# A change to a kernel

A Trainium2 kernel in raw Bass. Each change is traced through the code before it is run; then its result is given, and at the end why.

## The inputs

From the reference program:

~~~python
kernel_name = 'mk_gnn_ffn_d1_gnn_r8_70e40d'
~~~

The reference program's inputs, by name, type and shape:

~~~text
x: float32 [6250, 256]
src: int32 [206250]
dst: int32 [206250]
edge_type_8: int32 [206250]
L0_gnn_weight: float32 [8, 256, 256]
L0_gnn_h_bias: float32 [256]
L0_gnn_loop_weight: float32 [256, 256]
L0_ffn_attention_mask: float32 [8, 1, 1, 512]
L0_ffn_wr: float32 [256, 1]
L0_ffn_br: float32 [1]
L0_ffn_w1: float32 [256, 1024]
L0_ffn_b1: float32 [1024]
L0_ffn_w2: float32 [1024, 256]
L0_ffn_b2: float32 [256]
~~~

## The kernel

This version passes the check below. Parts that the changes do not touch are left out, as marked.

~~~python
import math
import concourse.bass as bass
from concourse import mybir
from contextlib import ExitStack
P = 128
F32 = mybir.dt.float32
BF16 = mybir.dt.bfloat16
I32 = mybir.dt.int32
ALU = mybir.AluOpType
ACT = mybir.ActivationFunctionType
AX = mybir.AxisListType
def gnn_ffn_program(nc, x, src, dst, edge_type, rel_w, h_bias, loop_w, wr, br, w1, b1, w2, b2, out):
    N, D = x.shape
    E = src.shape[0]
    R = rel_w.shape[0]
# ... lines 16 to 18 left out
    NB = -(-N // P)
    LAST = N - (NB - 1) * P
# ... lines 21 to 23 left out
    J = 3
    EP = 128
    GE = J * EP
    WHOLE_PAIR = J * P
    PAIRS_FULL = E // WHOLE_PAIR
    SLOTS = 8
    RING = 16
    STAGES = 2
    TURNS = (2, 3)
    LAG = 2
    AHEAD = 7
    NG_FULL = E // GE
    NG = -(-E // GE)
    NGT = -(-NG // 8) * 8
    LOAD = 8
    CONSTS = 7
    GT = 5
    ROW = GT * P
    W = P // R
    KR = KC * R
    OPEN = P + W
    WAIT_CLEAR = 3
    LOOP, LOOP_TAKE, CLOSE, CLEAR, RELATION, ENTER, DEVIATE, NORM = -1, 0, 1, 2, 2, 4, 5, 6
    TURN, TURN_TAKE, UP, GELU, DOWN, LEAVE = 7, 8, 9, 10, 12, 13
    TICKS = NG + LAG + LEAVE
    def closing_group(b):
        share = (b + 1) * P / N
        if share >= 1:
            return NG - 1
# ... lines 53 to 58 stand in the diff
    SELECTED = max(1, int(0.5 * N)) - 1
    SCALE = 0.7071067811865476
    EPS = 1e-5
    FFN_STEPS = 7
    BANK = 512
    assert NB == NCH * CH and NCH % 2 == 1 and NGT <= GT * P and W * R == P
    ctx = ExitStack()
    with ctx:
        def sb(name, shape, dt=F32):
            return ctx.enter_context(nc.sbuf_tensor(name, shape, dt))
        def sem(name):
            return ctx.enter_context(nc.semaphore(name))
# ... lines 71 to 74 left out
        acc = sb("acc", [P, NB, D])
# ... lines 76 to 79 left out
        gather_rows = sb("gather_rows", [P, NGT, J], I32)
        keys = sb("keys", [P, NGT, J], BF16)
        sums = sb("sums", [P, KR, 2 * OPEN])
        closed = sb("closed", [P, KR, P])
        onehot = sb("onehot", [P, SLOTS, J, P])
        hidden = sb("hidden", [P, HC, P])
        flat = acc[:, :, :].rearrange("p b d -> p (b d)")
        def edge_area(k):
# ... lines 88 to 99 stand in the diff
        chunk_rows = [ring_rows[:, c * CH:(c + 1) * CH, :] for c in range(NCH - 1)] + [closed_rows[:, 0:CH, :]]
        loop_sb = sb("loop_sb", [P, KC, D])
        normed_x = sb("normed_x", [P, D])
        normed_x_t = sb("normed_x_t", [P, KC, P])
        x_block = sb("x_block", [P, D])
        resid = sb("resid", [P, D])
        position = sb("position", [1, NGT], I32)
        stage = sb("stage", [P, STAGES, D])
# ... lines 108 to 114 stand in the diff
        stats = sb("stats", [P, 6])
        moments = sb("moments", [P, 2])
        deviation = sb("deviation", [P, 1])
        rstd = sb("rstd", [P, 1])
        eps = sb("eps", [P, 1])
        zero = sb("zero", [P, 1])
        one = sb("one", [P, 1])
# ... lines 122 to 124 left out
        bias_b = sb("bias_b", [P, D])
        b2_b = sb("b2_b", [P, D])
# ... lines 127 to 131 left out
        one_rows = one[:, 0:1].broadcast_to([P, P])
        def areas(of):
            at = [0]
            def take(n, dt=F32):
                a = of[:, at[0]:at[0] + n]
                at[0] += n
                return a if dt is F32 else a.bitcast(dt)
            return take
        general_rows_sb, general_messages = (closed[:, h * KR // 2:(h + 1) * KR // 2, :].rearrange("p k n -> p (k n)")
                                             for h in range(2))
        early = areas(hidden[:, :, :].rearrange("p m n -> p (m n)"))
        edge_src, edge_type_i, edge_dst = (early(J, I32) for _ in range(3))
        edge_type_f, edge_dst_f, shifted = (early(J) for _ in range(3))
        of_relation = early(R)
        block_first = early(NB)
# ... lines 147 to 153 stand in the diff
        before = rt(P)
        pick_counts, digits, candidates, reached = (rt(15) for _ in range(4))
        above_count, floor_, passed, quota, real, pad_key = (rt(1) for _ in range(6))
        tied, above, key_hi, key_lo, zeros, keep = (rt(NB) for _ in range(6))
        key_i, sign_i, half_i = (rt(NB, I32) for _ in range(3))
        tie_base = rt(NB + 1)
        banks = [ctx.enter_context(nc.psum_tensor(f"bank{i}", [P, BANK], F32)) for i in range(8)]
        columns = banks[7][:, 0:P]
        pads_set = sem("pads_set")
# ... lines 163 to 169 stand in the diff
        rel_in = sem("rel_in")
        small_in = sem("small_in")
        ffn_w_in = sem("ffn_w_in")
        norm_step = sem("norm_step")
        norm_deviation = sem("norm_deviation")
        norm_scaled = sem("norm_scaled")
# ... lines 176 to 178 left out
        acc_ready = sem("acc_ready")
# ... lines 180 to 182 left out
        bounds_set = sem("bounds_set")
# ... lines 184 to 187 left out
        src_f_ready = sem("src_f_ready")
        index_step = sem("index_step")
        keys_flat = sem("keys_flat")
# ... lines 191 to 193 left out
        bad_ready = sem("bad_ready")
        bad_total = sem("bad_total")
        row_step = sem("row_step")
# ... lines 197 to 238 left out
        full_tiles = NG_FULL // P
        rest = NG_FULL - full_tiles * P
        last_first = (NCH - 1) * CH
        last_whole = (N - last_first * P) // CH
        last_rest = N - last_first * P - last_whole * CH
        block = ctx.enter_context(nc.Block())
        @block.sync
        def _(sp):
            sp.wait_ge(pads_set, 1)
            sp.dma_start(src_s[:, 0:full_tiles, :], src[0:full_tiles * P * GE].rearrange("(t p e) -> p t e", p=P, e=GE)).then_inc(src_in, 16)
# ... lines 249 to 254 stand in the diff
                sp.wait_ge(norm_pool_ready, c + 1)
# ... lines 256 to 263 stand in the diff
                         allow_slow_non_contiguous=True).then_inc(small_in, 16)
            for k in range(KC):
                sp.dma_start(rel_sb[:, k, :].rearrange("p (r o) -> p r o", r=R),
                             rel_w[:, k * P:(k + 1) * P, :].rearrange("r p o -> p r o")).then_inc(rel_in, 16)
            sp.dma_start(w1_sb[:, :, :], w1.rearrange("(k p) h -> p k h", p=P)).then_inc(ffn_w_in, 16)
            sp.dma_start(w2_sb[:, :, :], w2.rearrange("(m p) d -> p m d", p=P)).then_inc(ffn_w_in, 16)
# ... lines 270 to 272 left out
            sp.wait_ge(stored, 16 * NCH)
            sp.dma_start(normed_x[:, :], table_blocks[0]).then_inc(normed_x_in, 16)
            sp.dma_start(x_block[:, :], x_blocks[0]).then_inc(x_block_in, 16)
            def keep_residual(b):
                sp.wait_ge(resid_ready, b + 1)
                sp.dma_start(residual_blocks[b], resid[:, :]).then_inc(resid_stored, 16)
            for b in range(1, NB):
                sp.wait_ge(loop_turned, b)
                sp.dma_start(normed_x[:, :], table_blocks[b]).then_inc(normed_x_in, 16)
                sp.wait_ge(agg_taken, b + 1)
                if b < NB - 1:
                    sp.dma_start(x_block[:, :], x_blocks[b]).then_inc(x_block_in, 16)
                else:
                    sp.dma_start(x_block[0:LAST, :], x[(NB - 1) * P:N, :]).then_inc(x_block_in, 16)
                keep_residual(b - 1)
            keep_residual(NB - 1)
            sp.wait_ge(summed, NG)
            sp.wait_ge(agg_ready, NB + 1)
            sp.wait_ge(resid_stored, 16 * NB)
            for c in range(NCH):
                sp.dma_start(chunk_rows[c], residual_chunks[c]).then_inc(resid_in[c], 16)
            for q in range(NB // 4):
                sp.wait_ge(output_ready, 4 * q + 4)
                sp.dma_start(out[4 * q * P:4 * (q + 1) * P, :].rearrange("(b p) d -> p b d", p=P),
                             acc[:, 4 * q:4 * q + 4, :]).then_inc(written, 16)
            sp.wait_ge(output_ready, NB)
            sp.dma_start(out[(NB - 1) * P:N, :], acc[0:LAST, NB - 1, :]).then_inc(written, 16)
            sp.wait_ge(written, 16 * (NB // 4 + 1))
        @block.gpsimd
        def _(pool):
            nc.gpsimd.memset(src_s[:, GT - 1, :], 0).then_inc(pads_set, 1)
# ... lines 304 to 307 left out
                pool.dma_start(chunk_rows[c], x_chunks[c]).then_inc(x_in[c], 16)
            pool.wait_ge(node_pad_set, 1)
            pool.dma_start(closed_rows[0:last_whole, 0:CH, :],
                           x[last_first * P:last_first * P + last_whole * CH, :].rearrange("(p v) d -> p v d", v=CH)).then_inc(x_last_in, 16)
            pool.dma_start(closed_rows[last_whole:last_whole + 1, 0:last_rest, :],
                           x[N - last_rest:N, :].rearrange("(p v) d -> p v d", p=1)).then_inc(x_last_in, 16)
# ... lines 314 to 324 stand in the diff
            nc.gpsimd.memset(one[:, :], 1.0).then_inc(consts, 1)
            nc.gpsimd.iota(iota0[:, :], [[1, P]], base=0, channel_multiplier=0,
                           allow_small_or_imprecise_dtypes=True).then_inc(consts, 1)
            nc.gpsimd.iota(part[:, :], [[0, 1]], base=0, channel_multiplier=1,
                           allow_small_or_imprecise_dtypes=True).then_inc(consts, 1)
            nc.gpsimd.iota(block_first[:, :], [[P, NB]], base=0, channel_multiplier=0,
                           allow_small_or_imprecise_dtypes=True).then_inc(consts, 1)
# ... lines 332 to 337 stand in the diff
                pool.wait_ge(norm_scaled, 2 * c + 2)
                pool.sem_inc(pool_carrier, 1)
                for v in range(ACT_TILES, CH):
# ... lines 341 to 354 stand in the diff
                    pool.wait_ge(summed, g - RING + 1)
                for j in range(J):
                    pool.indirect_dma_start(messages[0:EP, g % RING, j * D:(j + 1) * D], None, table,
                                            bass.IndirectOffsetOnAxis(ap=gather_rows[0:EP, g, j:j + 1], axis=0)).then_inc(gathered[g % RING], 16)
            pool.wait_ge(stored, 16 * NCH)
            pool.wait_ge(slab_taken, GT)
            pool.sem_inc(pool_carrier, 1)
# ... lines 362 to 365 left out
            def general_load(g, whole):
                for to, a in ((edge_src, src), (edge_type_i, edge_type), (edge_dst, dst)):
                    for first, n, parts in (((0, J, P),) if whole else ((0, (E - g * WHOLE_PAIR) // P, P),
                                                                       ((E - g * WHOLE_PAIR) // P, 1, (E - g * WHOLE_PAIR) % P))):
                        if n == 0 or parts == 0:
                            continue
                        piece = a[0:PAIRS_FULL * WHOLE_PAIR].rearrange("(g j p) -> g p j", p=P, j=J)[g] if whole else \
                            a[g * WHOLE_PAIR + first * P:g * WHOLE_PAIR + first * P + n * parts].rearrange("(j p) -> p j", p=parts)
                        pool.dma_start(to[0:parts, first:first + n], piece,
# ... lines 375 to 380 left out
            with pool.If(flag > 0):
                pool.sem_inc(general_added, 1)
                with pool.Fori(0, PAIRS_FULL) as g:
                    pool.wait_ge(general_added, g * NB + 1)
                    pool.sem_inc(pool_carrier, 1)
                    general_load(g, True)
                    pool.wait_ge(general_in, 48 * (g + 1))
                    pool.sem_inc(pool_carrier, 1)
# ... lines 389 to 398 left out
            for g in range(RING, NG):
                gather(g)
        @block.scalar
        def _(act):
            for s in (ffn_norm_t, ffn_gelu, slot_cleared):
                act.sem_inc(s, 1)
# ... lines 405 to 407 left out
            def norm_chunk(c):
                act.wait_ge(norm_scaled, 2 * c + 2)
                act.sem_inc(wait_carrier, 1)
                for v in range(ACT_TILES):
                    last = nc.scalar.activation(chunk_rows[c][:, v, :], chunk_rows[c][:, v, :], ACT.Identity,
                                                bias=chunk_shift[:, c, v:v + 1], scale=chunk_rstd[:, c, v:v + 1])
                last.then_inc(norm_ready, 1)
            def take_tables(kind):
                for n in range(kind * GT, (kind + 1) * GT):
                    k, t = n // GT, n % GT
                    to = (gather_rows, keys)[k]
                    width = min(P, NGT - t * P)
                    act.wait_ge(slab_turned, n + 1)
                    nc.scalar.activation(to[0:EP, t * P:t * P + width, :].rearrange("p g j -> p j g"),
                                         banks[n % 2][0:EP, 0:J * P].rearrange("p (j g) -> p j g", j=J)[:, :, 0:width],
                                         ACT.Copy).then_inc(slab_taken, 1)
            act.wait_ge(consts, CONSTS)
            deviate_chunk(0)
            for c in range(NCH):
                if c + 1 < NCH:
                    deviate_chunk(c + 1)
# ... lines 429 to 434 stand in the diff
                nc.scalar.activation(stage[:, g % STAGES, :], banks[g % STAGES][:, 0:D], ACT.Copy).then_inc(staged, 1)
            def close(b):
                act.wait_ge(carried, b + 1)
                act.wait_ge(agg_ready, b + 1)
                nc.scalar.activation(closed[:, :, :], sums[:, :, (b & 1) * OPEN:(b & 1) * OPEN + P], ACT.Copy).then_inc(closed_ready, 1)
            def clear(b):
                act.wait_ge(closed_ready, b + 1)
                nc.scalar.activation(sums[:, :, (b & 1) * OPEN:(b & 1) * OPEN + OPEN],
                                     zero[:, 0:1].unsqueeze(1).broadcast_to([P, KR, OPEN]), ACT.Copy).then_inc(slot_cleared, 1)
            def loop_take(b):
                act.wait_ge(loop_turned, b + 1)
                act.wait_ge(agg_ready, b + 1)
                nc.scalar.activation(normed_x_t[:, :, :].rearrange("p k n -> p (k n)"), banks[4][:, 0:D],
                                     ACT.Copy).then_inc(loop_t_ready, 1)
# ... lines 449 to 451 left out
            def ffn_turn_take(b):
                act.wait_ge(ffn_turned, b + 2)
                act.wait_ge(ffn_up, b + 1)
                nc.scalar.activation(normed_t[:, :, :].rearrange("p k n -> p (k n)"), banks[4][:, 0:D],
                                     ACT.Copy).then_inc(ffn_norm_t, 1)
            def ffn_activate(b, half):
                if half == 0:
                    act.wait_ge(ffn_up, b + 2)
                    act.wait_ge(ffn_down, b + 1)
                for m in range(half * HC // 2, (half + 1) * HC // 2):
                    last = nc.scalar.activation(hidden[:, m, :], banks[5 + m // 4][:, m % 4 * P:(m % 4 + 1) * P],
# ... lines 463 to 471 stand in the diff
                if g - CLOSE in closing:
                    close(closing[g - CLOSE])
                if g - CLEAR in closing:
                    clear(closing[g - CLEAR])
                if g - DEVIATE in closing:
# ... lines 477 to 485 left out
        def _(pe):
            for s in (ffn_turned, ffn_up, ffn_down, agg_ready):
                pe.sem_inc(s, 1)
            pe.wait_ge(consts, CONSTS)
            def turn_tables(k):
                slab = (src_f, key_s)[k]
                pe.wait_ge((src_f_ready, keys_flat)[k], 1)
                for t in range(GT):
                    n = k * GT + t
                    if n > 1:
                        pe.wait_ge(slab_taken, n - 1)
                    for j in range(J):
# ... lines 498 to 509 stand in the diff
            pe.wait_ge(tables_ready, 1)
            def general_pair(g):
                for j in range(J):
                    n = J * g + j
                    pe.wait_ge(general_rows, 16 * J * (g + 1))
                    pe.wait_ge(general_message, n + 1)
                    for k in range(KC):
                        last = nc.tensor.transpose(banks[5][:, k * P:(k + 1) * P],
                                                   general_rows_sb[:, j * D + k * P:j * D + (k + 1) * P], ident[:, :])
                    last.then_inc(general_turned, 1)
                    pe.wait_ge(general_t, n + 1)
                    for q in range(4):
                        for k in range(KC):
                            last = nc.tensor.matmul(banks[q][:, :], normed_t[:, k, :], rel_sb[:, k, q * BANK:(q + 1) * BANK],
                                                    start=(k == 0), stop=(k == KC - 1))
                    last.then_inc(general_products, 1)
                pe.wait_ge(general_message, J * g + J + 1)
                pe.sem_inc(wait_carrier, 1)
                with pe.Fori(0, NB) as b:
                    n = g * NB + b
                    pe.wait_ge(general_onehot, n + 1)
                    for j in range(J):
                        last = nc.tensor.matmul(banks[4][:, 0:D], onehot[:, SLOTS - 1, j, :], general_messages[:, j * D:(j + 1) * D],
                                                start=(j == 0), stop=(j == J - 1))
                    last.then_inc(general_summed, 1)
# ... lines 535 to 539 left out
            def sum_group(g):
# ... lines 541 to 544 left out
                for j in range(J):
                    last = nc.tensor.matmul(banks[g % STAGES][:, 0:D], onehot[0:EP, g % SLOTS, j, :],
                                            messages[0:EP, slot, j * D:(j + 1) * D], start=(j == 0), stop=(j == J - 1))
                last.then_inc(summed, 1)
            def turn_group(g):
# ... lines 550 to 552 left out
                for k in range(KC):
                    last = nc.tensor.transpose(banks[TURNS[g % 2]][:, k * P:(k + 1) * P],
                                               stage[:, g % STAGES, k * P:(k + 1) * P], ident[:, :])
                last.then_inc(turned, 1)
            def loop_turn(b):
                pe.wait_ge(normed_x_in, 16 * b + 16)
                pe.wait_ge(ffn_norm_t, b + 1)
                for k in range(KC):
                    last = nc.tensor.transpose(banks[4][:, k * P:(k + 1) * P], normed_x[:, k * P:(k + 1) * P], ident[:, :])
                last.then_inc(loop_turned, 1)
            def relation_products(b, k):
# ... lines 564 to 569 left out
                for r in range(R):
                    nc.tensor.matmul(banks[4][:, 0:D], closed[:, k * R + r, :], rel_sb[:, k, r * D:(r + 1) * D],
                                     start=(k == 0 and r == 0), stop=False)
                last = nc.tensor.matmul(banks[4][:, 0:D], normed_x_t[:, k, :], loop_sb[:, k, :],
                                        start=False, stop=(k == KC - 1))
                if k == KC - 1:
                    last.then_inc(agg_ready, 1)
            def ffn_turn(b):
                pe.wait_ge(ffn_norm, b + 1)
                for k in range(KC):
                    last = nc.tensor.transpose(banks[4][:, k * P:(k + 1) * P], normed[:, k * P:(k + 1) * P], ident[:, :])
                last.then_inc(ffn_turned, 1)
            def ffn_first(b, first=0, past=HC):
                if b == 0 and first == 0:
                    pe.wait_ge(ffn_w_in, 32)
                if first == 0:
                    pe.wait_ge(ffn_norm_t, b + 2)
                    pe.wait_ge(ffn_done, 2 * b + 1)
                for m in range(first, past):
                    for k in range(KC):
                        last = nc.tensor.matmul(banks[5 + m // 4][:, m % 4 * P:(m % 4 + 1) * P],
                                                w1_sb[:, k, m * P:(m + 1) * P], normed_t[:, k, :],
                                                start=(k == 0), stop=(k == KC - 1))
                if past == HC:
                    last.then_inc(ffn_up, 1)
            def ffn_second(b, first=0, past=HC):
                if first == 0:
                    pe.wait_ge(ffn_gelu, b + 2)
                for m in range(first, past):
                    last = nc.tensor.matmul(banks[5][:, 0:D], hidden[:, m, :], w2_sb[:, m, :],
                                            start=(m == 0), stop=(m == HC - 1))
                if past == HC:
                    last.then_inc(ffn_down, 1)
            for g in range(TICKS):
                if LAG <= g < NG + LAG:
                    turn_group(g - LAG)
                if g < NG:
# ... lines 607 to 618 left out
            for r in range(8):
# ... lines 620 to 624 left out
                nc.tensor.matmul(banks[0][:, 0:15], one_rows, pick_counts[:, :], start=True, stop=True).then_inc(counts_out, 1)
            pe.wait_ge(counts_in, 9)
            nc.tensor.matmul(banks[0][:, 0:1], one_rows, above_count[:, :], start=True, stop=True)
            nc.tensor.matmul(banks[1][:, 0:NB], one_rows, tied[:, :], start=True, stop=True)
            nc.tensor.matmul(banks[2][:, 0:NB], before[:, :], tied[:, :], start=True, stop=True).then_inc(counts_out, 1)
        @block.vector
        def _(dve):
            V = nc.vector
            count = {}
            for s in (agg_taken, ffn_done):
                dve.sem_inc(s, 1)
            def link(s, ins):
                count[s.name] = count.get(s.name, 0) + 1
                ins.then_inc(s, 1)
                dve.wait_ge(s, count[s.name])
            def moments_of(c):
# ... lines 641 to 643 left out
                dve.sem_inc(wait_carrier, 1)
                for v in range(CH):
                    V.bn_aggr(chunk_moments[:, c, v, :], chunk_stats[:, c, v, :]).then_inc(norm_step, 1)
            def factors_of(c):
                dve.wait_ge(norm_deviation, c + 1)
                V.reciprocal(chunk_rstd[:, c, :], chunk_deviation[:, c, :]).then_inc(norm_scaled, 1)
                dve.wait_ge(norm_scaled, 2 * c + 1)
                V.scalar_tensor_tensor(chunk_shift[:, c, :], chunk_moments[:, c, :, 0], -1.0, chunk_rstd[:, c, :], ALU.mult, ALU.mult).then_inc(norm_scaled, 1)
            def index(ins):
# ... lines 653 to 697 stand in the diff
                else:
                    dve.wait_ge(x_last_in, 32)
                moments_of(c)
            load_moments(0)
            for c in range(NCH):
# ... lines 703 to 711 stand in the diff
            dve.sem_inc(tables_ready, 1)
            def build(q):
                u = 2 * q % SLOTS
                V.tensor_tensor(onehot[0:EP, u:u + 2, :, :].rearrange("p u j c -> p (u j) c"),
                                columns[0:EP, :].unsqueeze(1).broadcast_to([EP, 2 * J, P]),
                                keys[0:EP, 2 * q:2 * q + 2, :].rearrange("p g j -> p (g j)").unsqueeze(2).broadcast_to([EP, 2 * J, P]),
                                ALU.is_equal).then_inc(onehot_ready, 1)
            V.tensor_copy(columns, iota0[:, :]).then_inc(columns_ready, 1)
            dve.wait_ge(columns_ready, 1)
            dve.wait_ge(slab_taken, 2 * GT)
            build(0)
# ... lines 723 to 729 stand in the diff
                    dve.wait_ge(general_rows, 16 * J * (g + 1))
                    V.tensor_copy(edge_type_f[:, :], edge_type_i[:, :]).then_inc(general_cast, 1)
                    V.tensor_copy(edge_dst_f[:, :], edge_dst[:, :]).then_inc(general_cast, 1)
                    dve.wait_ge(general_cast, (2 + J * R) * g + 3)
                    for j in range(J):
                        n = J * g + j
                        V.tensor_scalar(of_relation[:, :], iota0[:, 0:R], edge_type_f[:, j:j + 1], None, ALU.is_equal).then_inc(general_cast, 1)
                        dve.wait_ge(general_turned, n + 1)
                        V.tensor_copy(normed_t[:, :, :].rearrange("p k n -> p (k n)"), banks[5][:, 0:D]).then_inc(general_t, 1)
                        dve.wait_ge(general_products, n + 1)
                        for r in range(R):
                            done = (2 + J * R) * g + 3 + j * R + r + 1
                            dve.wait_ge(general_cast, done)
                            to = general_messages[:, j * D:(j + 1) * D]
                            product = banks[r // 2][:, r % 2 * D:(r % 2 + 1) * D]
                            if r == 0:
                                ins = V.tensor_scalar(to, product, of_relation[:, 0:1], None, ALU.mult)
                            else:
                                ins = V.scalar_tensor_tensor(to, product, of_relation[:, r:r + 1], to, ALU.mult, ALU.add)
                            ins.then_inc(general_message if r == R - 1 else general_cast, 1)
                        dve.wait_ge(general_message, n + 2)
                        dve.sem_inc(wait_carrier, 1)
                    with dve.Fori(0, NB) as b:
                        n = g * NB + b
                        dve.wait_ge(general_added, n + 1)
                        V.tensor_scalar(shifted[:, :], edge_dst_f[:, :], block_first[:, bass.ds(b, 1)], None,
                                        ALU.subtract).then_inc(general_shift, 1)
                        dve.wait_ge(general_shift, n + 1)
                        for j in range(J):
                            last = V.tensor_scalar(onehot[:, SLOTS - 1, j, :], iota0[:, :], shifted[:, j:j + 1], None, ALU.is_equal)
                        last.then_inc(general_onehot, 1)
                        dve.wait_ge(general_summed, n + 1)
                        V.scalar_tensor_tensor(acc[:, b, :], banks[4][:, 0:D], SCALE, acc[:, b, :],
                                               ALU.mult, ALU.add).then_inc(general_added, 1)
# ... lines 764 to 766 left out
            def load_places(g):
                registers = [dve.alloc_register(f"place{g + n}") for n in range(LOAD)]
                dve.load(registers, position[0:1, g:g + LOAD])
                return [dve.snap(register, donate=True, min_val=0, max_val=OPEN + P - 1) for register in registers]
            def add_group(g, places):
                dve.wait_ge(turned, g + 1)
                to = bass.ds(places[g % LOAD], W)
# ... lines 774 to 777 left out
                if g - 1 - WAIT_CLEAR in closed_at:
                    dve.wait_ge(slot_cleared, closed_at[g - 1 - WAIT_CLEAR] + 2)
                V.scalar_tensor_tensor(sums[:, :, to], banks[TURNS[g % 2]][:, 0:D].rearrange("p (n m) -> p n m", m=W),
                                       regular[:, 0:1], sums[:, :, to], ALU.mult, ALU.add).then_inc(sum_taken, 1)
            def carry(b):
                slot = (b & 1) * OPEN
                dve.wait_ge(sum_taken, closes[b] + 1)
                dve.wait_ge(slot_cleared, b + 1)
                V.tensor_tensor(sums[:, :, OPEN - slot:OPEN - slot + W], sums[:, :, slot + P:slot + P + W],
                                sums[:, :, OPEN - slot:OPEN - slot + W], ALU.add).then_inc(carried, 1)
# ... lines 788 to 790 left out
            def ffn_enter(b):
                dve.wait_ge(agg_ready, b + 2)
                dve.wait_ge(x_block_in, 16 * b + 16)
                V.scalar_tensor_tensor(x1[:, :], banks[4][:, 0:D], SCALE, x_block[:, :], ALU.mult, ALU.add).then_inc(agg_taken, 1)
                dve.wait_ge(agg_taken, b + 2)
                step(b, 1, V.tensor_tensor(x1[:, :], x1[:, :], acc[:, b, :], ALU.add))
                step(b, 2, V.bn_stats(stats[:, :], x1[:, :]))
                V.bn_aggr(moments[:, :], stats[:, :]).then_inc(ffn_step, 1)
            def ffn_normalize(b):
# ... lines 800 to 803 left out
                V.tensor_scalar(normed[:, :], x1[:, :], moments[:, 0:1], rstd[:, 0:1],
                                ALU.subtract, ALU.mult).then_inc(ffn_norm, 1)
# ... lines 806 to 808 left out
                V.tensor_tensor(resid[:, :], x1[:, :], normed[:, :], ALU.add).then_inc(resid_ready, 1)
                dve.wait_ge(resid_ready, b + 1)
                dve.sem_inc(ffn_step, 1)
                V.tensor_tensor_reduce(out=x1[:, :], in0=normed[:, :], in1=wr_b[:, :], scale=1.0, scalar=0.0,
                                       op0=ALU.mult, op1=ALU.add, accum_out=w_block[:, 0:1]).then_inc(ffn_step, 1)
                dve.wait_ge(ffn_step, FFN_STEPS * b + 6)
                V.tensor_scalar(w_all[:, b:b + 1], w_block[:, 0:1], br_b[:, 0:1], None, ALU.add).then_inc(ffn_step, 1)
            def ffn_leave(b):
                dve.wait_ge(ffn_step, FFN_STEPS * b + 7)
                dve.wait_ge(ffn_down, b + 2)
                V.tensor_tensor(acc[:, b, :], banks[5][:, 0:D], b2_b[:, :], ALU.add).then_inc(ffn_done, 1)
                dve.wait_ge(ffn_done, 2 * b + 2)
                V.tensor_scalar(acc[:, b, :], acc[:, b, :], w_all[:, b:b + 1],
                                None, ALU.mult).then_inc(ffn_done, 1)
            def routing_constants():
                link(pick_step, V.tensor_scalar(before[:, :], iota0[:, :], part[:, 0:1], None, ALU.is_gt))
                link(pick_step, V.memset(zeros[:, :], 0.0))
                link(pick_step, V.tensor_scalar(real[:, :], part[:, :], float(LAST), None, ALU.is_lt))
                link(pick_step, V.tensor_scalar(pad_key[:, :], real[:, :], 40000.0, -40000.0, ALU.mult, ALU.add))
                link(pick_step, V.tensor_scalar(digits[:, :], iota0[:, 0:15], 1.0, None, ALU.add))
                link(pick_step, V.memset(tie_base[:, 0:1], 0.0))
# ... lines 830 to 838 stand in the diff
                    if n % LOAD == 0:
                        places = load_places(n)
                    add_group(n, places)
                    if n % 2 == 1 and n + AHEAD < NG:
                        build((n + AHEAD) // 2)
                if g in closing:
# ... lines 845 to 852 left out
            w_bits = w_all[:, :].bitcast(I32)
            link(pick_step, V.tensor_scalar(sign_i[:, :], w_bits, 31, 0x7FFFFFFF, ALU.arith_shift_right, ALU.bitwise_and))
# ... lines 855 to 857 left out
            link(pick_step, V.tensor_scalar(half_i[:, :], key_i[:, :], 0xFFFF, None, ALU.bitwise_and))
            link(pick_step, V.tensor_copy(key_lo[:, :], half_i[:, :]))
            link(pick_step, V.tensor_scalar(key_hi[:, NB - 1:NB], key_hi[:, NB - 1:NB], real[:, 0:1], pad_key[:, 0:1], ALU.mult, ALU.add))
            def radix_round(r, keys, shift):
                link(pick_step, V.tensor_scalar(candidates[:, :], digits[:, :], float(1 << shift), floor_[:, 0:1], ALU.mult, ALU.add))
                link(pick_step, V.tensor_tensor(compared[:, :, :], keys.unsqueeze(1).broadcast_to([P, 15, NB]),
                                                candidates[:, :].unsqueeze(2).broadcast_to([P, 15, NB]), ALU.is_ge))
                V.tensor_reduce(pick_counts[:, :], compared[:, :, :], AX.X, ALU.add).then_inc(counts_in, 1)
                dve.wait_ge(counts_out, r + 1)
                link(pick_step, V.tensor_scalar(reached[:, :], banks[0][:, 0:15], float(SELECTED), None, ALU.is_ge))
                link(pick_step, V.tensor_reduce(passed[:, :], reached[:, :], AX.X, ALU.add))
                link(pick_step, V.scalar_tensor_tensor(floor_[:, :], passed[:, :], float(1 << shift), floor_[:, :], ALU.mult, ALU.add))
            for r in range(4):
                radix_round(r, key_hi[:, :], 12 - 4 * r)
            link(pick_step, V.tensor_scalar(above[:, :], key_hi[:, :], floor_[:, 0:1], 65536.0, ALU.is_gt, ALU.mult))
            link(pick_step, V.tensor_scalar(tied[:, :], key_hi[:, :], floor_[:, 0:1], None, ALU.is_equal))
            link(pick_step, V.tensor_scalar(key_lo[:, :], key_lo[:, :], 1.0, None, ALU.add))
            link(pick_step, V.tensor_tensor(key_lo[:, :], key_lo[:, :], tied[:, :], ALU.mult))
            link(pick_step, V.tensor_tensor(key_lo[:, :], key_lo[:, :], above[:, :], ALU.add))
            link(pick_step, V.tensor_scalar(key_lo[:, :], key_lo[:, :], -1.0, None, ALU.add))
# ... lines 878 to 881 left out
            link(pick_step, V.tensor_scalar(above[:, :], key_lo[:, :], floor_[:, 0:1], None, ALU.is_gt))
            link(pick_step, V.tensor_scalar(tied[:, :], key_lo[:, :], floor_[:, 0:1], None, ALU.is_equal))
            V.tensor_reduce(above_count[:, :], above[:, :], AX.X, ALU.add).then_inc(counts_in, 1)
            dve.wait_ge(counts_out, 9)
            link(pick_step, V.tensor_scalar(quota[:, :], banks[0][:, 0:1], -1.0, float(SELECTED), ALU.mult, ALU.add))
            link(pick_step, V.tensor_copy(key_hi[:, :], banks[1][:, 0:NB]))
            link(pick_step, V.tensor_tensor_scan(tie_base[:, 1:NB + 1], key_hi[:, :], zeros[:, :], 0.0, ALU.add, ALU.add))
            link(pick_step, V.tensor_tensor(keep[:, :], banks[2][:, 0:NB], tie_base[:, 0:NB], ALU.add))
            link(pick_step, V.tensor_scalar(keep[:, :], keep[:, :], quota[:, 0:1], None, ALU.is_lt))
            link(pick_step, V.tensor_tensor(keep[:, :], keep[:, :], tied[:, :], ALU.mult))
            link(pick_step, V.tensor_tensor(keep[:, :], keep[:, :], above[:, :], ALU.add))
            dve.wait_ge(ffn_done, 2 * NB + 1)
            for b in range(NB):
# ... lines 895 to 897 left out
                V.scalar_tensor_tensor(acc[:, b, :], acc[:, b, :], keep[:, b:b + 1], chunk_rows[c][:, v, :],
                                       ALU.mult, ALU.add).then_inc(output_ready, 1)
_NAMES = ["x", "src", "dst", "edge_type_8", "L0_gnn_weight", "L0_gnn_h_bias", "L0_gnn_loop_weight",
# ... lines 901 to 917 left out
~~~

## The check

Each version is built for the chip and then run in the instruction-level simulator with its race detector on. The run must end, and the outputs must be finite and agree with the reference within bounds. A version can fail by a data race, a semaphore race, a deadlock, NaN or inf, wrong values, a read of memory that it has not written, or a refusal by the build. The simulator fills memory that was never written with NaN and refuses most reads of bytes that still belong to an earlier tile.

## Change 1, to the kernel above

~~~diff
--- before.py
+++ after.py
@@ -53,6 +53,7 @@
         spread = 5 * math.sqrt(E * share * (1 - share))
         return min(NG - 1, math.ceil((share * E + spread) / GE) - 1)
     closes = [closing_group(b) for b in range(NB)]
+    BOUNDS = 2 * NB + 1 - (closes[NB - 1] + 1 + WAIT_CLEAR >= NG)
     closed_at = {g: b for b, g in enumerate(closes)}
     closing = {g + LAG: b for b, g in enumerate(closes)}
     assert len(closing) == NB and NG % 2 == 0 and all(closes[b] + LEAVE < closes[b + 2] for b in range(NB - 2))
@@ -88,12 +89,6 @@
             return flat[:, k * GT * GE:(k + 1) * GT * GE]
         src_s, type_s, dst_s = (edge_area(k).bitcast(I32).rearrange("p (t e) -> p t e", t=GT) for k in range(3))
         src_f, key_s = (edge_area(k).rearrange("p (t e) -> p t e", t=GT) for k in (3, 4))
-        def row_area(k, dt=F32):
-            a = flat[0:1, k * ROW:(k + 1) * ROW]
-            return a if dt is F32 else a.bitcast(dt)
-        gmin_i, block_i = row_area(0, I32), row_area(1, I32)
-        offset_i, parity_i = row_area(2, I32), row_area(3, I32)
-        block_f, below, beyond = row_area(4), row_area(5), row_area(6)
         lowest_block, highest_block = (flat[0:1, 5 * GT * GE + k * ROW:5 * GT * GE + k * ROW + NG] for k in range(2))
         ring_rows = messages[:, :, :].rearrange("p s (v d) -> p (s v) d", d=D)
         closed_rows = closed[:, :, :].rearrange("p k n -> p (k n)").rearrange("p (v d) -> p v d", d=D)
@@ -108,7 +103,6 @@
         flag_i = sb("flag_i", [1, 1], I32)
         regular = sb("regular", [P, 1])
         bad = sb("bad", [P, 1])
-        violations = sb("violations", [1, 1])
         normed = sb("normed", [P, D])
         normed_t = sb("normed_t", [P, KC, P])
         x1 = sb("x1", [P, D])
@@ -147,7 +141,11 @@
         chunk_stats = early(NB * 6).rearrange("p (c v s) -> p c v s", c=NCH, v=CH)
         chunk_moments = early(NB * 2).rearrange("p (c v s) -> p c v s", c=NCH, v=CH)
         chunk_deviation, chunk_rstd, chunk_shift = (early(NB).rearrange("p (c v) -> p c v", c=NCH) for _ in range(3))
-        gmin, gspan = (early(GT) for _ in range(2))
+        gmin, block_f, offset_f = (early(GT) for _ in range(3))
+        gmin_i, block_i, parity_i, offset_i = (early(GT, I32) for _ in range(4))
+        bounds = early(2 * GT).rearrange("p (k t) -> p k t", k=2)
+        faults = early(3 * GT)
+        gspan, below, beyond = (faults[:, k * GT:(k + 1) * GT] for k in range(3))
         routing = sb("routing", [P, 15 * NB + P + 4 * 15 + 6 + 9 * NB + NB + 1])
         rt = areas(routing)
         compared = rt(15 * NB).rearrange("p (d b) -> p d b", d=15)
@@ -163,7 +161,12 @@
         node_pad_set = sem("node_pad_set")
         consts = sem("consts")
         src_in = sem("src_in")
-        edges_in = sem("edges_in")
+        dst_in = sem("dst_in")
+        type_in = sem("type_in")
+        bias_in = sem("bias_in")
+        bounds_clear = sem("bounds_clear")
+        bounds_turned = sem("bounds_turned")
+        offsets_ready = sem("offsets_ready")
         x_in = [sem(f"x_in{c}") for c in range(NCH - 1)]
         x_last_in = sem("x_last_in")
         loop_in = sem("loop_in")
@@ -249,6 +252,7 @@
             sp.dma_start(src_s[0:rest, full_tiles, :], src[full_tiles * P * GE:NG_FULL * GE].rearrange("(p e) -> p e", e=GE)).then_inc(src_in, 16)
             sp.dma_start(src_s[rest:rest + 1, full_tiles, 0:E - NG_FULL * GE],
                          src[NG_FULL * GE:E].rearrange("(p e) -> p e", p=1)).then_inc(src_in, 16)
+            sp.dma_start(bias_b[:, :], h_bias.rearrange("(o d) -> o d", o=1).broadcast_to([P, D])).then_inc(bias_in, 16)
             sp.dma_start(loop_sb[:, :, :], loop_w.rearrange("(k p) o -> p k o", p=P)).then_inc(loop_in, 16)
             def store(c):
                 sp.wait_ge(norm_ready, c + 1)
@@ -256,8 +260,7 @@
                 sp.dma_start(table_chunks[c], chunk_rows[c]).then_inc(stored, 16)
             for c in range(NCH):
                 store(c)
-            for to, a in ((bias_b, h_bias), (b2_b, b2)):
-                sp.dma_start(to[:, :], a.rearrange("(o d) -> o d", o=1).broadcast_to([P, D])).then_inc(small_in, 16)
+            sp.dma_start(b2_b[:, :], b2.rearrange("(o d) -> o d", o=1).broadcast_to([P, D])).then_inc(small_in, 16)
             sp.dma_start(wr_b[:, :], wr.rearrange("d o -> o d").broadcast_to([P, D])).then_inc(small_in, 16)
             sp.dma_start(br_b[:, :], br.rearrange("(o d) -> o d", o=1).broadcast_to([P, 1])).then_inc(small_in, 16)
             sp.dma_start(b1_col[:, :], b1.rearrange("(m p) -> p m", p=P),
@@ -314,11 +317,11 @@
             nc.gpsimd.memset(dst_s[:, GT - 1, :], -1).then_inc(pads_set, 1)
             nc.gpsimd.memset(type_s[:, GT - 1, :], 0).then_inc(pads_set, 1)
             pool.wait_ge(pads_set, 3)
-            for a, to in ((dst, dst_s), (edge_type, type_s)):
-                pool.dma_start(to[:, 0:full_tiles, :], a[0:full_tiles * P * GE].rearrange("(t p e) -> p t e", p=P, e=GE)).then_inc(edges_in, 16)
-                pool.dma_start(to[0:rest, full_tiles, :], a[full_tiles * P * GE:NG_FULL * GE].rearrange("(p e) -> p e", e=GE)).then_inc(edges_in, 16)
+            for a, to, landed in ((dst, dst_s, dst_in), (edge_type, type_s, type_in)):
+                pool.dma_start(to[0:rest, full_tiles, :], a[full_tiles * P * GE:NG_FULL * GE].rearrange("(p e) -> p e", e=GE)).then_inc(landed, 16)
                 pool.dma_start(to[rest:rest + 1, full_tiles, 0:E - NG_FULL * GE],
-                               a[NG_FULL * GE:E].rearrange("(p e) -> p e", p=1)).then_inc(edges_in, 16)
+                               a[NG_FULL * GE:E].rearrange("(p e) -> p e", p=1)).then_inc(landed, 16)
+                pool.dma_start(to[:, 0:full_tiles, :], a[0:full_tiles * P * GE].rearrange("(t p e) -> p t e", p=P, e=GE)).then_inc(landed, 16)
             nc.gpsimd.memset(ident[:, :], 0.0).then_inc(node_pad_set, 1)
             nc.gpsimd.memset(eps[:, :], EPS).then_inc(consts, 1)
             nc.gpsimd.memset(zero[:, :], 0.0).then_inc(consts, 1)
@@ -332,6 +335,14 @@
             pool.wait_ge(node_pad_set, 2)
             nc.gpsimd.affine_select(out=ident[:, :], in_=ident[:, :], compare_op=ALU.not_equal, fill=1.0,
                                     base=0, pattern=[[-1, P]], channel_multiplier=1).then_inc(consts, 1)
+            def set_bounds(k, of, lag):
+                for b in range(NB + 1):
+                    first = closes[b - 1] + 1 + lag if b else 0
+                    last = min(closes[b] + 1 + lag if b < NB else NG, NG)
+                    if first < last:
+                        nc.gpsimd.memset(of[:, first:last], float(b + k)).then_inc(bounds_set, 1)
+            nc.gpsimd.memset(bounds[:, 0, :], 0.0).then_inc(bounds_clear, 1)
+            nc.gpsimd.memset(bounds[:, 1, :], float(NB)).then_inc(bounds_clear, 1)
             pool.wait_ge(src_in, 16 * 3)
             nc.gpsimd.tensor_copy(src_f, src_s).then_inc(src_f_ready, 1)
             for c in range(NCH):
@@ -341,14 +352,11 @@
                     last = nc.gpsimd.tensor_scalar(chunk_rows[c][:, v, :], chunk_rows[c][:, v, :], chunk_rstd[:, c, v:v + 1],
                                                    chunk_shift[:, c, v:v + 1], ALU.mult, ALU.add)
                 last.then_inc(norm_pool_ready, 1)
+                if c == 1:
+                    set_bounds(0, lowest_block, 0)
+                if c == 3:
+                    set_bounds(1, highest_block, WAIT_CLEAR)
             nc.gpsimd.memset(sums[:, :, :], 0.0).then_inc(sums_clear, 1)
-            pool.wait_ge(src_f_ready, 1)
-            for k, of, lag in ((0, lowest_block, 0), (1, highest_block, WAIT_CLEAR)):
-                for b in range(NB + 1):
-                    first = closes[b - 1] + 1 + lag if b else 0
-                    last = min(closes[b] + 1 + lag if b < NB else NG, NG)
-                    if first < last:
-                        nc.gpsimd.memset(of[:, first:last], float(b + k)).then_inc(bounds_set, 1)
             last_row = pool.to_reg(NB * P - 1)
             def gather(g):
                 if g >= RING:
@@ -429,6 +437,15 @@
                 norm_chunk(c)
                 if c == 1:
                     take_tables(0)
+            def fill_acc(first, past):
+                nc.scalar.activation(acc[:, first:past, :], bias_b[:, :].unsqueeze(1).broadcast_to([P, past - first, D]),
+                                     ACT.Copy).then_inc(acc_ready, 1)
+            act.wait_ge(bias_in, 16)
+            act.wait_ge(src_f_ready, 1)
+            fill_acc(0, GT * GE // D)
+            fill_acc(-(-3 * GT * GE // D), 4 * GT * GE // D)
+            act.wait_ge(bounds_turned, 1)
+            fill_acc(-(-5 * GT * GE // D), NB)
             take_tables(1)
             def stage_group(g):
                 act.wait_ge(summed, g + 1)
@@ -463,9 +480,10 @@
                                                 ACT.Gelu_apprx_tanh, bias=b1_col[:, m:m + 1])
                 if half == 1:
                     last.then_inc(ffn_gelu, 1)
-            act.wait_ge(small_in, 16 * 5)
+            act.wait_ge(small_in, 16 * 4)
             act.wait_ge(tables_ready, 1)
-            nc.scalar.activation(acc[:, :, :], bias_b[:, :].unsqueeze(1).broadcast_to([P, NB, D]), ACT.Copy).then_inc(acc_ready, 1)
+            fill_acc(GT * GE // D, -(-3 * GT * GE // D))
+            fill_acc(4 * GT * GE // D, -(-5 * GT * GE // D))
             for g in range(TICKS):
                 if g < NG:
                     stage_group(g)
@@ -498,12 +516,19 @@
                         last = nc.tensor.transpose(banks[n % 2][0:EP, j * P:(j + 1) * P], slab[:, t, j * EP:(j + 1) * EP], ident[:, :])
                     last.then_inc(slab_turned, 1)
             turn_tables(0)
-            pe.wait_ge(keys_flat, 1)
+            pe.wait_ge(bounds_set, BOUNDS)
+            for k, of in ((0, lowest_block), (1, highest_block)):
+                for t in range(GT):
+                    n = min(P, NG - t * P)
+                    last = nc.tensor.matmul(banks[2][0:n, k * GT + t:k * GT + t + 1], of[:, t * P:t * P + n], one[0:1, 0:1],
+                                            start=True, stop=True)
+            last.then_inc(bounds_turned, 1)
+            turn_tables(1)
+            pe.wait_ge(offsets_ready, 1)
             for t in range(GT):
-                last = nc.tensor.matmul(banks[(4, 7)[t // 4]][0:1, t % 4 * P:(t % 4 + 1) * P], gmin[:, t:t + 1],
+                last = nc.tensor.matmul(banks[(4, 7)[t // 4]][0:1, t % 4 * P:(t % 4 + 1) * P], offset_f[:, t:t + 1],
                                         ident[:, :], start=True, stop=True)
             last.then_inc(spread, 1)
-            turn_tables(1)
             pe.wait_ge(bad_ready, 1)
             pe.wait_ge(slab_taken, 2 * GT)
             nc.tensor.matmul(banks[0][:, 0:1], one_rows, bad[:, :], start=True, stop=True).then_inc(bad_total, 1)
@@ -653,45 +678,45 @@
                 link(index_step, ins)
             def row(ins):
                 link(row_step, ins)
+            def bounds_stage():
+                dve.wait_ge(bounds_clear, 2)
+                dve.wait_ge(bounds_turned, 1)
+                turned_bounds = banks[2][:, 0:2 * GT].rearrange("p (k t) -> p k t", k=2)
+                index(V.tensor_copy(bounds[:, :, 0:GT - 1], turned_bounds[:, :, 0:GT - 1]))
+                index(V.tensor_copy(bounds[0:NG - (GT - 1) * P, :, GT - 1:], turned_bounds[0:NG - (GT - 1) * P, :, GT - 1:]))
             def index_stage():
-                dve.wait_ge(edges_in, 16 * 6)
+                dve.wait_ge(dst_in, 16 * 3)
                 last_tile = key_s[:, GT - 1, :]
                 index(V.tensor_scalar(last_tile, dst_s[:, GT - 1, :], 0.0, 16384.0, ALU.is_lt, ALU.mult))
                 index(V.tensor_tensor(last_tile, last_tile, dst_s[:, GT - 1, :], ALU.add))
                 whole = GT - 1
                 index(V.tensor_reduce(gmin[:, 0:whole], dst_s[:, 0:whole, :], AX.X, ALU.min))
                 index(V.tensor_reduce(gmin[:, whole:], key_s[:, whole:, :], AX.X, ALU.min))
+                index(V.tensor_scalar_min(gmin, gmin, float(N - 1)))
+                index(V.tensor_tensor(key_s, dst_s, gmin.unsqueeze(2).broadcast_to([P, GT, GE]), ALU.subtract))
+                dve.wait_ge(type_in, 16 * 3)
+                V.scalar_tensor_tensor(key_s, type_s, float(W), key_s, ALU.mult, ALU.add).then_inc(keys_flat, 1)
+            def offset_stage():
+                index(V.tensor_copy(gmin_i, gmin))
+                index(V.tensor_scalar(offset_i, gmin_i, P - 1, None, ALU.bitwise_and))
+                index(V.tensor_scalar(block_i, gmin_i, P.bit_length() - 1, None, ALU.logical_shift_right))
+                index(V.tensor_copy(block_f, block_i))
+                index(V.tensor_tensor(below, bounds[:, 0, :], block_f, ALU.is_gt))
+                index(V.tensor_tensor(beyond, block_f, bounds[:, 1, :], ALU.is_gt))
+                index(V.tensor_tensor(block_f, block_f, bounds[:, 0, :], ALU.max))
+                index(V.tensor_tensor(block_f, block_f, bounds[:, 1, :], ALU.min))
+                index(V.tensor_copy(block_i, block_f))
+                index(V.tensor_scalar(parity_i, block_i, 1, None, ALU.bitwise_and))
+                V.scalar_tensor_tensor(offset_f, parity_i, float(OPEN), offset_i, ALU.mult, ALU.add).then_inc(offsets_ready, 1)
+            def fault_stage():
                 index(V.tensor_reduce(gspan, dst_s, AX.X, ALU.max))
-                index(V.tensor_scalar_min(gmin, gmin, float(N - 1)))
                 index(V.tensor_tensor(gspan, gspan, gmin, ALU.subtract))
-                index(V.tensor_tensor(key_s, dst_s, gmin.unsqueeze(2).broadcast_to([P, GT, GE]), ALU.subtract))
-                V.scalar_tensor_tensor(key_s, type_s, float(W), key_s, ALU.mult, ALU.add).then_inc(keys_flat, 1)
                 index(V.tensor_scalar(gspan, gspan, float(W), None, ALU.is_ge))
-                index(V.tensor_reduce(bad[:, :], gspan, AX.X, ALU.add))
-            def window_stage():
-                dve.wait_ge(src_f_ready, 1)
+                V.tensor_reduce(bad[:, :], faults, AX.X, ALU.add).then_inc(bad_ready, 1)
+            def position_stage():
                 dve.wait_ge(spread, 1)
-                V.tensor_copy(gmin_i[:, 0:BANK], banks[4][0:1, :]).then_inc(row_step, 1)
-                V.tensor_copy(gmin_i[:, BANK:ROW], banks[7][0:1, 0:ROW - BANK]).then_inc(row_step, 1)
-                count[row_step.name] = 2
-                dve.wait_ge(row_step, 2)
-                row(V.tensor_scalar(offset_i, gmin_i, P - 1, None, ALU.bitwise_and))
-                row(V.tensor_scalar(block_i, gmin_i, P.bit_length() - 1, None, ALU.logical_shift_right))
-                row(V.tensor_copy(block_f, block_i))
-            def order_stage():
-                dve.wait_ge(bounds_set, 2 * NB + 1 - (closes[NB - 1] + 1 + WAIT_CLEAR >= NG))
-                row(V.tensor_tensor(below[:, 0:NG], lowest_block, block_f[:, 0:NG], ALU.is_gt))
-                row(V.tensor_tensor(beyond[:, 0:NG], block_f[:, 0:NG], highest_block, ALU.is_gt))
-                row(V.tensor_tensor(below[:, 0:NG], below[:, 0:NG], beyond[:, 0:NG], ALU.add))
-                row(V.tensor_reduce(violations[:, :], below[:, 0:NG], AX.X, ALU.add))
-                row(V.tensor_tensor(bad[0:1, :], bad[0:1, :], violations[:, :], ALU.add))
-                dve.sem_inc(bad_ready, 1)
-                row(V.tensor_tensor(block_f[:, 0:NG], block_f[:, 0:NG], lowest_block, ALU.max))
-                row(V.tensor_tensor(block_f[:, 0:NG], block_f[:, 0:NG], highest_block, ALU.min))
-                row(V.tensor_copy(block_i, block_f))
-                row(V.tensor_scalar(parity_i, block_i, 1, None, ALU.bitwise_and))
-                row(V.scalar_tensor_tensor(offset_i, parity_i, float(OPEN), offset_i, ALU.mult, ALU.add))
-                row(V.tensor_copy(position[:, :], offset_i[:, 0:NGT]))
+                row(V.tensor_copy(position[:, 0:BANK], banks[4][0:1, :]))
+                row(V.tensor_copy(position[:, BANK:NGT], banks[7][0:1, 0:NGT - BANK]))
             def load_moments(c):
                 if c < NCH - 1:
                     dve.wait_ge(x_in[c], 16)
@@ -703,9 +728,11 @@
                 if c + 1 < NCH:
                     load_moments(c + 1)
                 factors_of(c)
+            bounds_stage()
             index_stage()
-            window_stage()
-            order_stage()
+            offset_stage()
+            fault_stage()
+            position_stage()
             dve.wait_ge(bad_total, 1)
             row(V.tensor_scalar(regular[:, :], banks[0][:, 0:1], 0.0, None, ALU.is_equal))
             row(V.tensor_scalar(flag_i[:, :], regular[0:1, :], -1.0, 1.0, ALU.mult, ALU.add))
@@ -723,7 +750,7 @@
             dve.wait_ge(sums_clear, 1)
             flag = dve.value_load(flag_i[0:1, 0:1], min_val=0, max_val=1)
             with dve.If(flag > 0):
-                dve.wait_ge(acc_ready, 1)
+                dve.wait_ge(acc_ready, 5)
                 for s in (general_message, general_cast):
                     dve.sem_inc(s, 1)
                 def general_pair(g):
@@ -830,9 +857,9 @@
                 link(pick_step, V.memset(floor_[:, :], -32768.0))
             dve.wait_ge(small_in, 16 * 5)
             routing_constants()
-            dve.wait_ge(acc_ready, 1)
             for q in range(1, (AHEAD + 1) // 2):
                 build(q)
+            dve.wait_ge(acc_ready, 5)
             for g in range(TICKS):
                 n = g - LAG
                 if 0 <= n < NG:
~~~

### Trace

1. The hunks in order.
 - `BOUNDS` names the memset count formerly written in `order_stage`.
 - The row areas at the start of `flat` go, and so does `violations`.
 - `gmin`, `block_f`, `offset_f`, four I32 tiles, `bounds` and `faults` are carved from `early` (inside `hidden`).
 - `edges_in` becomes `dst_in` and `type_in`. New semaphores are `bias_in`, `bounds_clear`, `bounds_turned` and `offsets_ready`.
 - SP loads `bias_b` early on `bias_in`. The two-tensor loop on `small_in` becomes one load of `b2_b`.
 - Pool loads the edges per semaphore, clears `bounds`, and runs `set_bounds` at c == 1 and c == 3.
 - ACT fills `acc` in five pieces, three early and two after `tables_ready`. Its `small_in` wait becomes `16 * 4`.
 - PE turns the bounds into bank 2, then the tables, then spreads `offset_f` into banks 4 and 7.
 - DVE gets `bounds_stage`, `offset_stage`, `fault_stage` and `position_stage`. Its `acc_ready` waits become 5, and one moves past the builds.

2. Edge loads. `dst_in` receives three DMAs, 48, and DVE waits `16 * 3`. `type_in` is the same, waited before `key_s` reads `type_s`. Both follow `pool.wait_ge(pads_set, 3)`, so the pad memsets come first. Each wait asks for the full total, which the Trainium skill's DMA page requires before data counts as landed. Closed.

3. Bounds. Could the wait on `bounds_set` hang? `set_bounds(0, ...)` covers b = 0..NB, and `set_bounds(1, ...)` loses one memset when its last range is empty. The total is 2*NB + 1 or 2*NB + 2 less the empty ranges, the same expression the old DVE wait used over the same loops, now as `BOUNDS`. The calls need c == 3. `acc` must hold 5 * 1920 + 2 * 640 = 10880 columns. With BANK 512 holding two D-wide products, D = 256, so NB is at least 43. With CH at most the 8 rows of `closed_rows`, NCH is at least 6, so c == 3 exists. Pool's progress there needs `norm_scaled`, made by the DVE norm loop, which precedes `bounds_stage`. No cycle closes here.

4. Bank 2. Ten single-column matmuls write columns k * 5 + t, each start and stop in one. The later `start` flags clear bits, not data, so earlier columns survive. DVE copies t = 0..3 on 128 partitions and t = 4 on NG - 512 partitions, exactly those written. The remaining `bounds` partitions hold 0 and NB from the memsets, ordered by `dve.wait_ge(bounds_clear, 2)`. Operands `of` on partition 0 and `one[0:1, 0:1]` both have K = 1. PE next writes banks 0 and 1 in `turn_tables(1)`, so DVE reading bank 2 does not collide. Group turns into bank 2 come only after `tables_ready`.

5. Offsets and faults. Each dependent DVE instruction goes through `index`, which increments and waits. `offset_f` ends on `offsets_ready`, which PE waits for. `faults` gathers `gspan`, `below` and `beyond`, all written through `index`, and the reduction increments `bad_ready`. PE reads `bad` after that wait. `position` takes 512 columns from bank 4 and NGT - 512 from bank 7, after `spread`; PE wrote 512 and 128 there. NGT is at most 640, so all of them are written.

6. `early` growth. The new tiles take 3*5 + 4*5 + 10 + 15 = 60 columns against 10 before, 50 words inside `hidden`, no new SBUF allocation. With NB = 49 the printed statistics take 12 * 49 = 588 of the 1024 columns HC = 8 would give. HC is in left-out lines, but banks 5 and 6 with m // 4 fit 8. No overflow is shown.

7. Early fills of `acc`. `fill_acc(0, 7)` covers flat 0..1791, inside `src_s`. Pool's cast has finished by `src_f_ready`. `fill_acc(23, 30)` covers 5888..7679, inside `src_f` (5760..7679). Its PE reads ended before `take_tables(0)` passed `slab_turned`. `fill_acc(38, NB)` starts at 9728, past `key_s` (7680..9599), and follows `bounds_turned`, after PE's reads of both bound rows. The two late pieces, 7..22 and 30..37, follow `tables_ready`, when DVE has finished with `dst_s`, `type_s` and `key_s`. PE's turns of `key_s` were taken by ACT itself in `take_tables(1)`. Five fills give `acc_ready` 5, the value both DVE waits ask for. Closed.

8. Could ACT's wait on `bounds_turned` block PE? PE increments it before `turn_tables(1)`, and `turn_tables(0)` needs only slabs ACT took at c == 1. PE's `offsets_ready` wait comes after `turn_tables(1)`, whose slabs ACT drains in `take_tables(1)`. DVE reaches `offset_stage` without needing `spread`. No cycle.

9. `small_in`. Before, SP gave it `bias_b`, `b2_b`, `wr_b`, `br_b` and `b1_col`: five DMAs, 80. After, `bias_b` is on `bias_in`, leaving `b2_b`, `wr_b`, `br_b` and `b1_col`: four DMAs, 64. ACT's wait was lowered to `act.wait_ge(small_in, 16 * 4)`, met at 64. Is there another waiter? The last hunk shows, as unchanged context, `dve.wait_ge(small_in, 16 * 5)` just before `routing_constants()`. It asks for 80, and the printed increments stop at 64.

10. Might a left-out line supply the missing 16? In the passing code both waits asked for 80, which the five printed DMAs give exactly. ACT's revised 64 agrees with exactly four remaining. Nothing printed raises it again.

11. Is that wait conditional? It stands at the body level of the DVE block, after the definition of `routing_constants` and outside `dve.If(flag > 0)`. DVE always reaches it. Beyond it lie `build(1)` to `build(3)` and every `add_group`. ACT and PE can stage and turn only a few groups: PE stalls for one-hot slots beyond `build(0)`, and for turn banks that `sum_taken` never frees. SP waits for `summed` or `loop_turned` progress and never finishes. The run cannot end.

12. Ranking. The unmatched DVE wait is certain on every schedule. The areas checked before it, the early `acc` fills being the riskiest, closed on their semaphores. The forecast is a hang at DVE's `small_in` wait for 80, with the semaphore resting at 64.

Verdict before the run: it deadlocks (chance of passing: 3 in 100).

### Result

The version deadlocked.

~~~text
DeadlockException: Deadlock detected!
simulate(): machine quiescent with 27 timeline(s) still parked — deadlock:
  core 0 I-16121: parked on SemWait { wait: SyncWait { sync_type: semaphore, id: 119, ant_name: Some("small_in"), wait_mode: sem_ge_imm, wait_value: Some(80), wait_reg: None }, receive_overhead_ns: 7 }
  core 0 I-6112: parked on SemWait { wait: SyncWait { sync_type: semaphore, id: 171, ant_name: Some("summed"), wait_mode: sem_ge_imm, wait_value: Some(3), wait_reg: None }, receive_overhead_ns: 8 }
[cut]
~~~

## Trying a fix

Step 9 found it: I-16121 waiting on `small_in` for 80 is DVE's `16 * 5`, against 64 supplied. I-6112, waiting on `summed` for 3, follows: `build(0)` serves only two groups. The message is cut. DVE must ask for 64, because `bias_b` now belongs to `bias_in`.

~~~diff
--- before.py
+++ after.py
@@ -856,5 +856,5 @@
                 link(pick_step, V.memset(tie_base[:, 0:1], 0.0))
                 link(pick_step, V.memset(floor_[:, :], -32768.0))
-            dve.wait_ge(small_in, 16 * 5)
+            dve.wait_ge(small_in, 16 * 4)
             routing_constants()
             for q in range(1, (AHEAD + 1) // 2):
~~~

Four DMAs on `small_in` bring it to exactly 64, so DVE passes and still knows that `b2_b`, `wr_b`, `br_b` and `b1_col` have landed in full. The bias reaches DVE through the five fills behind `acc_ready`. No count or space changes. What remains is a fault the hang hid, in the early fills, the bounds columns or the clamped positions; the fills' areas and waits close on the printed lines, so a pass is likely. Chance of passing: 88 in 100.

The patched version passed the check.

The pass confirms that four loads of 16 meet the lowered wait, and that the hang hid no second fault in the simulator; the patched version was not run on a chip. It does not prove the early fills or the bounds turn separately, since no run tested those hunks alone. The patch cures the fault: DVE still waits for every load left on `small_in`. It takes back no part of the change, and the printed lines show no other wait to mend.

## Why change 1 failed

The deciding rule is arithmetic from the code: a wait above the sum of all increments is never met. Before the change each of the two waits on the semaphore equalled that sum, which protected these lines. A chip would hang too (not run), since the Trainium skill's page on debugging hangs names unsatisfiable semaphore waits as a cause.

The trace in hindsight. The cause was reached: steps 9 to 11 decided it. Step 3 is false in "The total is 2*NB + 1 or 2*NB + 2 less the empty ranges". There are 2*NB + 2 ranges; `closes[NB - 1]` is NG - 1, so the last range is empty for both k, and 2*NB memsets remain, equal to `BOUNDS`. Its 10880 columns are 10240 + NG by the printed slices; NG is above 512, so NB is still at least 43. Its conclusion holds. Step 11's two reasons for PE's stall rested on left-out lines: the parked wait on `summed` for 3 agrees with the first, the one-hot slots, and a PE stopped there does not reach the turn of group 2, the first that reuses a turn bank; step 6 took the size of `hidden` as a supposition. The result confirms step 10's reading that no left-out line supplies the missing 16. The patched version's pass bears out, for the simulator, the early `acc` fills and the wait orders of steps 7 and 8.

To carry over. When a DMA is moved from a shared semaphore to its own, recount the increments left and compare every wait on the old semaphore, on every engine, with that sum; here ACT's wait was updated and DVE's was not.
